# A change to a kernel

A Trainium2 kernel in raw Bass. Each change is traced through the code before it is run; then its result is given, and at the end why.

## The inputs

From the reference program:

~~~python
kernel_name = 'mk_seq_postln_d1_jaxref_r8_0adee2'
~~~

The reference program's inputs, by name, type and shape:

~~~text
L0_attn_x: float32 [4, 1024, 128]
L0_attn_Wq: float32 [128, 128]
L0_attn_Wk: float32 [128, 128]
L0_attn_Wv: float32 [128, 128]
L0_attn_Wo: float32 [128, 128]
L0_attn_Wg1: float32 [128, 8]
L0_attn_Wg2: float32 [8, 128]
L0_attn_ln_w: float32 [128]
L0_attn_ln_b: float32 [128]
L0_ffn_gate_w: float32 [128, 8]
L0_ffn_Wg: float32 [8, 128, 352]
L0_ffn_Wu: float32 [8, 128, 352]
L0_ffn_Wd: float32 [8, 352, 128]
L0_ffn_Sg: float32 [128, 176]
L0_ffn_Su: float32 [128, 176]
L0_ffn_Sd: float32 [176, 128]
~~~

## The kernel

This version passes the check below. Parts that the changes do not touch are left out, as marked.

~~~python
import math
from contextlib import ExitStack
import numpy as np
import concourse.bass as bass
from concourse import mybir
TOKENS, CH, HEADS, HD = 4096, 128, 16, 8
P = 128
H = P // 2
TILES = TOKENS // P
SEQ = 1024
BATCH_TILES = SEQ // P
EPS = 1e-5
U = 4
EXPERTS, TOP, INNER, SHARED = 8, 2, 352, 176
IC = 3
SC = 2
SLOTS = 2 * P
REGION = TOKENS + SLOTS
SLOT_TILES = (TOP * TOKENS + EXPERTS * (SLOTS - 1)) // SLOTS
DUMMY = SLOT_TILES - TOP * TOKENS // SLOTS
ROW = 132
DEST, WEIGHT = 128, 129
R = 4
QUADS = TILES // R
XR, KR, TR, VR, GR, SR = 4, 4, 3, 5, 3, 3
LAST_STEP = TILES + 5
SPLIT_FROM = 10
FINALS, FT = 8, TILES // 8
SUMS_ON_DVE = 4
FINALS_ON_DVE = (6,)
YROWS = TOP * TOKENS + (EXPERTS + DUMMY) * SLOTS
FAR_BELOW = -3.0e38
def constants():
# ... lines 34 to 39 left out
    tab = lambda a: np.tile(a.reshape(BATCH_TILES, P, d).transpose(1, 0, 2), (1, TOKENS // SEQ, 1)).reshape(P, TILES * d)
# ... lines 41 to 44 left out
    parts = {"cos": tab(cos), "sin": tab(sin), "tri": tri, "own": own, "center": center, "identity": np.eye(P),
             "spread": (row[:, None] % 32) // HD == np.arange(4)[None, :],
             "countdown": np.tile(EXPERTS - np.arange(EXPERTS)[None, :], (P, 1)),
             "first": np.tile(np.arange(EXPERTS)[None, :] * REGION, (P, 1)),
             "row": np.arange(P)[:, None],
             "small": np.tile(np.array([[CH * EPS, EPS, -0.5]]), (P, 1))}
# ... lines 51 to 54 left out
def index_constants():
    p = np.arange(P)[:, None, None]
    pairs = (np.arange(TOP)[None, None, :] * TOKENS + np.arange(TILES)[None, :, None] + p * TILES).reshape(P, -1)
    return pairs.astype(np.int32)
def pad_rows():
    rows = np.zeros(((EXPERTS + DUMMY) * SLOTS, ROW), np.int32)
    rows[:, DEST] = TOP * TOKENS + np.arange(len(rows))
    return rows.view(np.float32)
def half_constants():
    r = np.arange(P)
    first = np.where(r[:, None] == 0, np.arange(EXPERTS)[None, :] * REGION, 0)
    return np.concatenate([r[:, None] < r[None, :], np.ones((P, P)), first], 1).astype(np.float16)
_, CONST_AT = constants()
CONST_W = sum(w for _, w in CONST_AT.values())
def build(nc, x, xT, Wqkv, Wg1T, Wg2, Wo, ln, gate_w, Wg, Wu, Wd, Sgu, Sd, consts, halves, indices, pads, out):
    f32, f16, i32, u32 = mybir.dt.float32, mybir.dt.float16, mybir.dt.int32, mybir.dt.uint32
    ALU, ACT, AX = mybir.AluOpType, mybir.ActivationFunctionType, mybir.AxisListType
    ctx = ExitStack()
    with ctx:
        sb = lambda n, s, d=f32: ctx.enter_context(nc.sbuf_tensor(n, s, d))
        ps = lambda n, s, d=f32: ctx.enter_context(nc.psum_tensor(n, s, d))
        sem = lambda n: ctx.enter_context(nc.semaphore(n))
        const_sb = sb("const_sb", [P, CONST_W])
        C = lambda k: const_sb[:, CONST_AT[k][0]:CONST_AT[k][0] + CONST_AT[k][1]]
# ... lines 79 to 93 left out
        router_w_hi = sb("router_w_hi", [P, EXPERTS], f16)
        router_w_lo = sb("router_w_lo", [P, EXPERTS], f16)
        silu_warm = sb("silu_warm", [P, 1])
        x_sb = sb("x_sb", [P, TILES, P])
        x1_rows = sb("x1_rows", [P, TILES, TOP, ROW])
        x1_halves = x1_rows[:, :, :, :].bitcast(f16)
        x1T = sb("x1T", [P, 2, TOKENS], f16)
        xT_ring = sb("xT_ring", [P, XR, P])
        qk = sb("qk", [P, KR, 2 * P])
        roped = sb("roped", [P, KR, 2 * P])
        turned_qk = sb("turned_qk", [P, 2, 2 * P])
        turns = sb("turns", [P, TR, 6 * P])
        v_rows = sb("v_rows", [P, KR, 2, P])
# ... lines 107 to 142 left out
        FFN_LOADS = 16 * (3 + 2 + IC)
# ... lines 144 to 173 left out
        rows = nc.dram_tensor("rows", [(EXPERTS + 1) * REGION, ROW], f32).ap()
        row_halves = rows.bitcast(f16)
        ydram = nc.dram_tensor("ydram", [YROWS, P], f32).ap()
# ... lines 177 to 185 left out
        logits_ps = b_p[:, 3 * P:3 * P + R * EXPERTS]
# ... lines 187 to 221 left out
        bank_p_written = sem("bank_p_written")
# ... lines 223 to 226 left out
        x_summed = sem("x_summed")
        x1_stats = sem("x1_stats")
        x1_moments = sem("x1_moments")
        x1_shift_done = sem("x1_shift_done")
        x1_done = sem("x1_done")
        x1_lo_done = sem("x1_lo_done")
        x1T_loaded = [sem(f"x1T_loaded{k}") for k in range(R)]
        rows_doubled = [sem(f"rows_doubled{k}") for k in range(2)]
        logits_read = sem("logits_read")
        marks_summed = sem("marks_summed")
        countdown_set = sem("countdown_set")
        route_step = sem("route_step")
        choice_marked = sem("choice_marked")
# ... lines 240 to 283 left out
        UPS_IN_STEPS, DOWNS_IN_STEPS = len(up_at), len(down_at)
        def tile(t):
            return 0 <= t < TILES
        def quad_routed(s):
            t = s - 5
            return t // R if tile(t) and t % R == R - 1 else None
        def rank_step(g):
            return R * g + R - 1 + 5 + (2 if g < QUADS - 1 else 1)
        def quad_ranked(s):
            return next((g for g in range(QUADS) if rank_step(g) == s), None)
        def quad_second(s):
            return quad_routed(s - 1) if quad_routed(s - 1) != QUADS - 1 and quad_routed(s) != QUADS - 1 else quad_routed(s)
        def summed(q, n):
            return x_sb[:, FT * q + n, :] if q < SUMS_ON_DVE else sum_banks[q][:, n * P:(n + 1) * P]
        def slot_steps(eng, body, n, after, peel):
            for i in range(peel):
                for j in range(U):
                    body(i, j)
            if peel < n // U:
                with eng.Fori(peel, n // U) as i:
                    for j in range(U):
                        body(i, j)
            for step in range(n // U * U, n + after):
                body(step // U, step % U)
        def exists(t, n=SLOT_TILES):
            return not isinstance(t, int) or 0 <= t < n
        def stage(i, j, lag):
            k = j + lag
            return exists(U * i + k), U * i + k, k % U, i + k // U
        @block.sync
        def _(sp):
# ... lines 315 to 321 left out
            for b in range(4):
                sp.dma_start(x_sb[:, 8 * b:8 * b + 8, :], x[SEQ * b:SEQ * (b + 1), :].rearrange("(t p) c -> p t c", p=P)).then_inc(x_loaded, 16)
            sp.dma_start(rows[EXPERTS * REGION:EXPERTS * REGION + DUMMY * SLOTS, :], pads[EXPERTS * SLOTS:, :]).then_inc(dummy_rows_stored, 16)
            w_down_chunks = w_down[:, :, :].rearrange("p e (c h) -> p e c h", c=IC)
# ... lines 326 to 335 left out
                    for c in range(IC):
                        n = min(P, INNER - c * P)
                        sp.dma_start(w_down_chunks[0:n, :, c, :], Wd[:, c * P:c * P + n, :].rearrange("e i h -> i e h")).then_inc(ffn_loaded, 16)
            def turn_x1(t):
                if not tile(t):
                    return
                sp.wait_ge(x1_lo_done, t + 1)
                sp.dma_start_transpose(x1T[:, :, t * P:(t + 1) * P], x1_halves[:, t, 0, 0:2 * P]).then_inc(x1T_loaded[t % R], 16)
                if t % R == R - 1:
                    quad = x1_halves[:, t + 1 - R:t + 1, :, 0:2 * P]
                    sp.dma_start(quad[:, :, 1, :], quad[:, :, 0, :]).then_inc(rows_doubled[t // R % 2], 16)
            for t in range(XR, TILES):
                sp.wait_ge(turned, t - XR + 1)
                sp.dma_start(xT_ring[:, t % XR, :], xT[:, t * P:(t + 1) * P]).then_inc(xT_loaded[t % XR], 16)
                if t % 2 == 0:
                    load_ffn(t // 2 - XR // 2)
                turn_x1(t - 7)
# ... lines 353 to 366 left out
            def load(i, j):
                t = U * i + j
                at = sp.value_load(tile_list[0:1, bass.ds(2 * t, 1)], min_val=0, max_val=EXPERTS * REGION + (DUMMY - 1) * SLOTS)
                at = sp.snap(at)
                if exists(t - U):
                    sp.wait_ge(expert_up_done[IC - 1], t - U + 1)
                    sp.wait_ge(table_loaded, 16)
                sp.dma_start_transpose(slots_T[:, j, :, :], row_halves[bass.ds(at, SLOTS), 0:2 * P]).then_inc(slots_loaded[j], 16)
                if exists(t - U):
                    sp.wait_ge(y_scattered[j], 32 * i)
                    sp.wait_ge(table_loaded, 16)
                sp.dma_start(slot_meta[:, j, :, :], rows[bass.ds(at, SLOTS), DEST:DEST + 2].rearrange("(b p) w -> p b w", p=P)).then_inc(meta_loaded[j], 16)
# ... lines 379 to 388 left out
            for q in range(FINALS):
# ... lines 390 to 392 left out
                else:
                    sp.wait_ge(normalised, FT * (q + 1 - on_dve))
                sp.dma_start(out[q * FT * P:(q + 1) * FT * P, :].rearrange("(t p) c -> p t c", p=P), x_sb[:, FT * q:FT * q + FT, :]).then_inc(out_stored, 16)
            sp.wait_ge(out_stored, 16 * FINALS)
            for k in range(U):
                sp.wait_ge(y_scattered[k], 32 * ((SLOT_TILES - k + U - 1) // U))
        @block.tensor
        def _(pe):
            pe.wait_ge(weights_loaded, 128)
            def proj(t):
                if not tile(t):
                    return
                pe.wait_ge(xT_loaded[t % XR], 16 * (t // XR + 1))
                if tile(t - 1):
                    pe.wait_ge(v_done, t)
                x_t = xT_ring[:, t % XR, :]
                nc.tensor.matmul(b_in[:, 0:3 * P], x_t, w_raw[:, :], start=True, stop=True).then_inc(projected, 1)
            def turn(t):
                if not tile(t):
                    return
                pe.wait_ge(roped_done, t + 1)
                if tile(t - 1):
                    pe.wait_ge(turns_copied, t); pe.wait_ge(gate_tanh_done, t)
                nc.tensor.matmul(gate_ps, w_gate[:, :], xT_ring[:, t % XR, :], start=True, stop=True)
                nc.tensor.transpose(b_turn[:, 0:P], roped[:, t % KR, P:2 * P], C("identity"))
                nc.tensor.transpose(b_turn[:, P:2 * P], roped[:, t % KR, 0:P], C("identity")).then_inc(turned, 1)
# ... lines 419 to 432 left out
            def products_of(t):
                if not tile(t):
                    return
                pe.wait_ge(v_done, t + 1)
                if tile(t - 1):
                    pe.wait_ge(products_masked, t)
                k = t % KR
                nc.tensor.matmul(products_ps, roped[:, k, P:2 * P], v_rows[:, k, :, :].rearrange("p a n -> p (a n)"), start=True, stop=True).then_inc(products_done, 1)
            def attend(t):
                if not tile(t):
# ... lines 443 to 456 left out
                            scores = masked_energies[:, t % 2, g, P * c + H * j:P * c + H * j + H]
                            mm = nc.tensor.matmul(outT[32 * g:32 * g + 32, H * c:H * c + H], v_spread[:, t % VR, c, 2 * g + j, :], scores,
                                                  start=False, stop=(j == 1), tile_position=(0, 32 * g), skip_group_check=True)
                mm.then_inc(attended, 1)
            def bank_p(s):
                routed = quad_routed(s - 1)
                if not (tile(s - 2) or tile(s - 5) or quad_ranked(s) is not None):
                    return
                if tile(s - 3):
                    pe.wait_ge(x_summed, s - 2)
                if routed is not None:
                    pe.wait_ge(logits_read, routed + 1)
                if quad_ranked(s - 1) is not None:
                    pe.wait_ge(rank_read, quad_ranked(s - 1) + 1)
                last = None
                if s == 5:
                    pe.wait_ge(setup_dve, 6)
                if tile(s - 5):
                    t = s - 5
                    pe.wait_ge(x1T_loaded[t % R], 16 * (t // R + 1))
                    o = logits_ps[:, (t % R) * EXPERTS:(t % R + 1) * EXPERTS]
                    xh, xl = x1T[:, 0, t * P:(t + 1) * P], x1T[:, 1, t * P:(t + 1) * P]
                    nc.tensor.matmul(o, xh, router_w_hi[:, :], start=True, stop=False)
                    nc.tensor.matmul(o, xl, router_w_hi[:, :], start=False, stop=False)
                    last = nc.tensor.matmul(o, xh, router_w_lo[:, :], start=False, stop=True)
                ranked = quad_ranked(s)
                if ranked is not None:
                    pe.wait_ge(choice_marked, ranked + 1)
                    if ranked:
                        pe.wait_ge(marks_summed, ranked)
                    marks = chosen[:, ranked % 2, 0:R, :].rearrange("p t e -> p (t e)")
                    earlier_marks = chosen[:, ranked % 2, R:, :].broadcast_to([P, R, EXPERTS])
                    nc.tensor.matmul(rank_ps, earlier_tokens, marks, start=True, stop=True)
                    for d in range(1, R):
                        nc.tensor.matmul(rank_ps[:, d * EXPERTS:], all_ones, marks[:, 0:(R - d) * EXPERTS], start=False, stop=True, skip_group_check=True)
                    ranks = rank_ps.rearrange("p (t e) -> p t e", e=EXPERTS)
                    nc.tensor.matmul(ranks, all_ones, first_places.unsqueeze(1).broadcast_to([P, R, EXPERTS]), start=False, stop=True, skip_group_check=True)
                    last = nc.tensor.matmul(ranks, all_ones, earlier_marks, start=False, stop=True, skip_group_check=True)
                    if ranked == QUADS - 1:
                        for t in range(R + 1):
                            nc.tensor.matmul(ends_ps, all_ones, chosen[:, ranked % 2, t, :], start=(t == 0), stop=False)
                        last = nc.tensor.matmul(ends_ps, all_ones, first_places, start=False, stop=True)
                if tile(s - 2):
                    pe.wait_ge(gated, s - 1)
                    last = nc.tensor.matmul(projected_out, gated_out[:, s % 2, :], rhs2[:, :], start=True, stop=True)
                last.then_inc(bank_p_written, 1)
            def shared_up(q):
                if q == 0:
                    pe.wait_ge(weights_hi_done, 1); pe.wait_ge(weights_lo_done, 1)
                    pe.wait_ge(weights_padded, 4); pe.wait_ge(ffn_loaded, FFN_LOADS)
                    pe.wait_ge(masked[0], TILES); pe.wait_ge(masked[1], TILES); pe.wait_ge(products_masked, TILES)
                for k in range(R):
                    pe.wait_ge(x1T_loaded[k], 16 * (q + 1))
                for c in range(SC):
                    if q:
                        pe.wait_ge(shared_hidden_done, 2 * q - 1 + c)
                    for gu in range(2):
                        bank = shared_up_banks[2 * gu + c]
                        w, wlo = shared_hi[:, gu, c * P:(c + 1) * P], shared_lo[:, gu, c * P:(c + 1) * P]
                        xh, xl = x1T[:, 0, q * 512:(q + 1) * 512], x1T[:, 1, q * 512:(q + 1) * 512]
                        nc.tensor.matmul(bank, w, xh, start=True, stop=False)
                        nc.tensor.matmul(bank, w, xl, start=False, stop=False)
                        nc.tensor.matmul(bank, wlo, xh, start=False, stop=True).then_inc(shared_up_done if gu else shared_gate_done, 1)
            def shared_down(q):
                k = q % 2
                if q == 0:
                    pe.wait_ge(gate_tanh_done, TILES); pe.wait_ge(turns_copied, TILES)
                if q == 1:
                    pe.wait_ge(gated, TILES)
                pe.wait_ge(shared_hidden_done, 2 * q + 2)
                if q >= 2:
# ... lines 528 to 536 left out
            nc.tensor.matmul(b_p[:, P:2 * P], g1T[:, :], g2[:, :], start=True, stop=True)
            nc.tensor.matmul(b_p[:, 2 * P:3 * P], ln_b_cols[:, :], wo[:, :], start=True, stop=True).then_inc(setup_products, 1)
            proj(1)
            pe.wait_ge(setup_act, 4)
# ... lines 541 to 557 left out
            def expert_of(t):
                return pe.value_load(tile_list[0:1, bass.ds(2 * t + 1, 1)], min_val=0, max_val=EXPERTS - 1)
# ... lines 560 to 586 left out
            pe.wait_ge(table_loaded, 16)
            pe.wait_ge(v_done, TILES)
            owner = [expert_of(0)] + [None] * (U - 1)
            shared_down(QUADS - 1)
# ... lines 591 to 593 left out
            def experts(i, j):
                t = U * i + j
                last_owner = owner[j - 1] if j else (expert_of(t - 1) if exists(t - 1) else None)
                if exists(t):
                    if not (isinstance(t, int) and t == 0):
                        owner[j] = expert_of(t)
                    up(i, j, owner[j])
                down(i, j, -1, last_owner)
            slot_steps(pe, experts, SLOT_TILES, 1, SLOT_TILES // U)
            def group(a, q):
                return a[:, FT * q:FT * q + FT, :].rearrange("p t c -> p (t c)")
# ... lines 605 to 608 left out
            for q in range(SUMS_ON_DVE, FINALS):
                pe.wait_ge(results_loaded[q], 32)
                nc.tensor.matmul(sum_banks[q], C("identity"), group(y0, q), start=False, stop=False, skip_group_check=True)
                nc.tensor.matmul(sum_banks[q], C("identity"), group(y1, q), start=False, stop=True, skip_group_check=True).then_inc(results_summed, 1)
        @block.scalar
        def _(act):
# ... lines 615 to 622 left out
            def silu_qk(t):
                act.wait_ge(projected, t + 1)
                if tile(t - KR):
                    act.wait_ge(cos_done, t - KR + 1); act.wait_ge(sin_done, t - KR + 1)
                nc.scalar.activation(qk[:, t % KR, :], b_in[:, 0:2 * P], ACT.Silu).then_inc(qk_silu_done, 1)
# ... lines 628 to 640 left out
            def queries_copy(t):
                if not tile(t):
                    return
                act.wait_ge(turned, t + 1)
                if tile(t - TR):
                    act.wait_ge(attended, t - TR + 1)
                for j in range(4):
                    nc.scalar.activation(turns[:, t % TR, j * P:(j + 1) * P], b_turn[:, P:2 * P], ACT.Copy, scale=C("spread")[:, j:j + 1])
            def keys_copy(t):
                if not tile(t):
                    return
                nc.scalar.activation(turns[:, t % TR, 4 * P:6 * P], b_turn[:, 0:2 * P], ACT.Copy).then_inc(turns_copied, 1)
                if tile(t - GR):
                    act.wait_ge(gated, t - GR + 1)
                nc.scalar.activation(gate_tanh[:, t % GR, :], gate_ps, ACT.Tanh, scale=0.5).then_inc(gate_tanh_done, 1)
            def squares(t):
                if not tile(t):
                    return
                if tile(t - 1):
                    act.wait_ge(squares_summed, t)
                if tile(t - 2):
                    act.wait_ge(var_eps_done, t - 1)
                nc.scalar.activation(squares_out[:, :], projected_out[:, 0:P], ACT.Square, accum_out=stat[:, t % 2, 0:1]).then_inc(squares_summed, 1)
            def normalise(t):
                if not tile(t):
                    return
                act.wait_ge(x1_shift_done, t + 1)
                for to in (x_sb[:, t, :], x1_halves[:, t, 0, 0:P]):
                    ins = nc.scalar.activation(to, x_plus[:, t % 2, :], ACT.Identity, scale=rstd[:, 1 - t % 2, 1:2], bias=x1_shift[:, t % 2:t % 2 + 1])
                ins.then_inc(x1_done, 1)
            def weigh(g):
                act.wait_ge(gap_done, g + 1)
                nc.scalar.activation(gap_tanh[:, :], gap[:, g % 2, :], ACT.Tanh, scale=0.5).then_inc(gap_tanh_done, 1)
                act.wait_ge(gap_tanh_done, g + 1)
                for c in range(TOP):
                    ins = nc.scalar.activation(x1_rows[:, R * g:R * g + R, c, WEIGHT:WEIGHT + 1], gap_tanh[:, :].unsqueeze(2), ACT.Copy,
                                               scale=(0.5, -0.5)[c], bias=0.5)
                ins.then_inc(weighed, 1)
            def split(e):
                if e < 0:
                    act.wait_ge(ffn_loaded, FFN_LOADS)
                    nc.scalar.activation(shared_hi[:, :, 0:SHARED], shared_staged[:, :, :], ACT.Copy).then_inc(weights_hi_done, 1)
                else:
                    nc.scalar.activation(w_hi[:, e, :, 0:INNER], ffn_staged[:, e, :, :], ACT.Copy).then_inc(weights_hi_done, 1)
            def shared(q):
                for c in range(SC):
                    act.wait_ge(shared_gate_done, 2 * q + c + 1)
                    if q >= 2:
                        act.wait_ge(shared_hidden_done, 2 * (q - 2) + c + 1)
                    elif q == 0 and c == 0:
                        act.wait_ge(attended, TILES)
                    nc.scalar.activation(shared_silu_T[:, q % 2, c, :], shared_up_banks[c], ACT.Silu).then_inc(shared_silu_done, 1)
            act.wait_ge(setup_pool, 4)
# ... lines 694 to 701 left out
            for s in range(LAST_STEP + 1):
                if tile(s - 2):
                    act.wait_ge(bank_p_written, s - 1)
                squares(s - 2)
                keys_copy(s)
# ... lines 707 to 719 left out
            def silu(i, j, c):
                t = U * i + j
                if exists(t - 2) and c == 0:
                    act.wait_ge(hidden_done, t - 1)
                act.wait_ge(expert_up_done[c], t + 1)
                nc.scalar.activation(silu_gate[:, j % 2, c, :], up_banks[j % 2][c][:, 0:SLOTS], ACT.Silu).then_inc(expert_silu_done[c], 1)
            def scale(i, j, lag):
                ok, t, k, r = stage(i, j, lag)
                if not ok:
                    return
                act.wait_ge(expert_y_done, t + 1); act.wait_ge(meta_loaded[k], 16 * (r + 1))
                if exists(t - U):
                    act.wait_ge(y_scattered[k], 32 * r)
                for b in range(2):
                    ins = nc.scalar.activation(scaled_y[:, k, b, :], y_ps[k % 2][:, b * P:(b + 1) * P], ACT.Copy, scale=slot_meta[:, k, b, 1:2])
                ins.then_inc(yscaled[k], 1)
            def experts(i, j):
                if exists(U * i + j):
                    for c in range(IC):
                        silu(i, j, c)
                scale(i, j, -1)
# ... lines 741 to 750 left out
        def _(dve):
# ... lines 752 to 756 left out
            def rope_cos(t):
                if not tile(t):
                    return
                dve.wait_ge(qk_silu_done, t + 1)
                if tile(t - KR):
                    dve.wait_ge(turned, t - KR + 1)
                    dve.wait_ge(products_done, t - KR + 1)
                cos = const_sb[:, CONST_AT["cos"][0] + t * HD:CONST_AT["cos"][0] + (t + 1) * HD].unsqueeze(1).broadcast_to([P, 2 * HEADS, HD])
                nc.vector.tensor_tensor(roped[:, t % KR, :].rearrange("p (h d) -> p h d", d=HD),
                                        qk[:, t % KR, :].rearrange("p (h d) -> p h d", d=HD), cos, ALU.mult).then_inc(cos_done, 1)
            def rope_add(t):
                if not tile(t):
                    return
                dve.wait_ge(cos_done, t + 1); dve.wait_ge(sin_done, t + 1)
                nc.vector.tensor_tensor(roped[:, t % KR, :], roped[:, t % KR, :], turned_qk[:, t % 2, :], ALU.add).then_inc(roped_done, 1)
            def mask(t, r):
                if not tile(t):
                    return
                dve.wait_ge(products_done if r else energies_done, t + 1)
                if tile(t - 2):
                    dve.wait_ge(attended, t - 1)
                tri = C("tri").unsqueeze(1).unsqueeze(1).broadcast_to([P, 2, 4, H])
                nc.vector.tensor_tensor(masked_energies[:, t % 2, 2 * r:2 * r + 2, :].rearrange("p c (b n) -> p c b n", n=H),
                                        b_es[:, 2 * r:2 * r + 2, 0:256].rearrange("p c (b n) -> p c b n", n=H), tri, ALU.mult).then_inc(masked[r], 1)
            def mask_products(t):
                if not tile(t):
                    return
                dve.wait_ge(products_done, t + 1)
                if tile(t - 2):
                    dve.wait_ge(attended, t - 1); dve.wait_ge(state_added, t - 1 - (t - 1) // BATCH_TILES)
                nc.vector.tensor_tensor(products[:, t % 2, :, :], products_ps.rearrange("p (a n) -> p a n", a=2),
                                        C("own").unsqueeze(1).broadcast_to([P, 2, P]), ALU.mult).then_inc(products_masked, 1)
            def gate(t):
                if not tile(t):
                    return
                dve.wait_ge(attended, t + 1); dve.wait_ge(gate_tanh_done, t + 1)
                if tile(t - 2):
                    dve.wait_ge(bank_p_written, t - 1)
                nc.vector.scalar_tensor_tensor(out=gated_out[:, t % 2, :], in0=gate_tanh[:, t % GR, :], scalar=1.0, in1=outT,
                                               op0=ALU.add, op1=ALU.mult).then_inc(gated, 1)
            def add_x(t):
                if not tile(t):
                    return
                if t % R == 0:
                    dve.wait_ge(x_biased, t // R + 1)
                dve.wait_ge(powers_done, t + 1)
                if tile(t - 2):
                    dve.wait_ge(x1_done, t - 1)
                nc.vector.scalar_tensor_tensor(out=x_plus[:, t % 2, :], in0=projected_out[:, P:2 * P], scalar=rstd[:, t % 2, 0:1], in1=x_sb[:, t, :],
                                               op0=ALU.mult, op1=ALU.add).then_inc(x_summed, 1)
            def x1_shifted(t):
                if not tile(t):
                    return
                dve.wait_ge(powers_done, t + 2); dve.wait_ge(x1_moments, t + 1)
                nc.vector.scalar_tensor_tensor(out=x1_shift[:, t % 2:t % 2 + 1], in0=stat[:, 1 - t % 2, 1:2], scalar=-1.0, in1=rstd[:, 1 - t % 2, 1:2],
                                               op0=ALU.mult, op1=ALU.mult).then_inc(x1_shift_done, 1)
            def x_stats(t):
                if not tile(t):
                    return
                dve.wait_ge(x_summed, t + 1)
                nc.vector.bn_stats(moment_parts[:, t % 2, :], x_plus[:, t % 2, :]).then_inc(x1_stats, 1)
            def x_moments(t):
                if not tile(t):
                    return
                dve.wait_ge(x1_stats, t + 1)
                nc.vector.bn_aggr(stat[:, 1 - t % 2, 1:3], moment_parts[:, t % 2, :]).then_inc(x1_moments, 1)
            def rows_lo(t):
                if not tile(t):
                    return
                dve.wait_ge(x1_done, t + 1)
                nc.vector.tensor_tensor(x1_halves[:, t, 0, P:2 * P], x_sb[:, t, :], x1_halves[:, t, 0, 0:P], ALU.subtract).then_inc(x1_lo_done, 1)
            link = [0]
            def route(ins):
                link[0] += 1
                ins.then_inc(route_step, 1)
                dve.wait_ge(route_step, link[0])
            wide = lambda a: a.unsqueeze(2).broadcast_to([P, R, EXPERTS])
            countdown = countdown_ps.unsqueeze(1).broadcast_to([P, R, EXPERTS])
            logits = logits_ps.rearrange("p (t e) -> p t e", e=EXPERTS)
            def choose_first(g):
                dve.wait_ge(bank_p_written, R * g + R - 1 + 5 - 1)
                route(nc.vector.tensor_reduce(top_logits[:, 0, :], logits, AX.X, ALU.max))
                route(nc.vector.tensor_tensor(is_top[:, :, :], logits, wide(top_logits[:, 0, :]), ALU.is_equal))
                route(nc.vector.tensor_tensor(is_top[:, :, :], is_top[:, :, :], countdown, ALU.mult))
                route(nc.vector.tensor_reduce(top_score[:, :], is_top[:, :, :], AX.X, ALU.max))
                route(nc.vector.tensor_tensor(one_hot[:, g % 2, 0, :, :], countdown, wide(top_score[:, :]), ALU.is_equal))
                nc.vector.scalar_tensor_tensor(out=rest_logits[:, :, :], in0=one_hot[:, g % 2, 0, :, :], scalar=FAR_BELOW, in1=logits,
                                               op0=ALU.mult, op1=ALU.add).then_inc(logits_read, 1)
            def choose_second(g):
                dve.wait_ge(logits_read, g + 1)
                route(nc.vector.tensor_reduce(top_logits[:, 1, :], rest_logits[:, :, :], AX.X, ALU.max))
                route(nc.vector.tensor_tensor(is_top[:, :, :], rest_logits[:, :, :], wide(top_logits[:, 1, :]), ALU.is_equal))
                route(nc.vector.tensor_tensor(is_top[:, :, :], is_top[:, :, :], countdown, ALU.mult))
                route(nc.vector.tensor_reduce(top_score[:, :], is_top[:, :, :], AX.X, ALU.max))
                route(nc.vector.tensor_tensor(one_hot[:, g % 2, 1, :, :], countdown, wide(top_score[:, :]), ALU.is_equal))
            def mark(g):
                nc.vector.tensor_tensor(chosen[:, g % 2, 0:R, :], one_hot[:, g % 2, 0, :, :], one_hot[:, g % 2, 1, :, :], ALU.add).then_inc(choice_marked, 1)
                if g >= 2:
                    dve.wait_ge(gap_tanh_done, g - 1)
                nc.vector.tensor_tensor(gap[:, g % 2, :], top_logits[:, 0, :], top_logits[:, 1, :], ALU.subtract).then_inc(gap_done, 1)
                if g < QUADS - 1:
                    dve.wait_ge(choice_marked, g + 1)
                    with nc.allow_low_precision("whole numbers up to 32, exact in either type"):
                        nc.vector.tensor_reduce(chosen[:, 1 - g % 2, R, :], chosen[:, g % 2, :, :].rearrange("p t e -> p e t"), AX.X, ALU.add).then_inc(marks_summed, 1)
            def locate(g):
                dve.wait_ge(bank_p_written, rank_step(g) - 1)
                nc.vector.tensor_tensor(picked_places[:, :, :, :], one_hot[:, g % 2, :, :, :],
                                        rank_ps.rearrange("p (t e) -> p t e", e=EXPERTS).unsqueeze(1).broadcast_to([P, TOP, R, EXPERTS]),
                                        ALU.mult).then_inc(rank_read, 1)
                dve.wait_ge(rank_read, g + 1)
                with nc.allow_low_precision("whole numbers below 2^24, exact in either type"):
                    nc.vector.tensor_reduce(place[:, g, :, :], picked_places[:, :, :, :], AX.X, ALU.add).then_inc(placed, 1)
            def shared_add(q):
                dve.wait_ge(shared_y_done, q + 1); dve.wait_ge(x1_done, R * q + R)
                nc.vector.tensor_tensor(x_sb[:, R * q:R * q + R, :], shared_y[q % 2].rearrange("p (t c) -> p t c", t=R), x_sb[:, R * q:R * q + R, :],
                                        ALU.add).then_inc(shared_added, 1)
            def shared_hidden(q):
                if q == 0:
                    dve.wait_ge(attended, TILES)
                for c in range(SC):
                    dve.wait_ge(shared_up_done, 2 * q + c + 1); dve.wait_ge(shared_silu_done, 2 * q + c + 1)
                    if q >= 2 and c == 0:
                        dve.wait_ge(shared_y_done, q - 1)
                    nc.vector.tensor_tensor(shared_hidden_T[:, q % 2, c, :], shared_silu_T[:, q % 2, c, :],
                                            shared_up_banks[2 + c], ALU.mult).then_inc(shared_hidden_done, 1)
            def split_lo(e):
                dve.wait_ge(weights_hi_done, e + 2)
                if e < 0:
                    nc.vector.tensor_tensor(shared_lo[:, :, 0:SHARED], shared_staged[:, :, :], shared_hi[:, :, 0:SHARED], ALU.subtract).then_inc(weights_lo_done, 1)
                else:
                    nc.vector.tensor_tensor(w_lo[:, e, :, 0:INNER], ffn_staged[:, e, :, :], w_hi[:, e, :, 0:INNER], ALU.subtract).then_inc(weights_lo_done, 1)
            table_link = [0]
            def table():
                def chain(ins):
                    table_link[0] += 1
                    ins.then_inc(table_step, 1)
                    dve.wait_ge(table_step, table_link[0])
                dve.wait_ge(bank_p_written, LAST_STEP - 1)
                chain(nc.vector.tensor_copy(base[:, :], ends_ps))
                nc.vector.tensor_copy(ends[:, :], base[:, :]).then_inc(table_made, 1)
                chain(nc.vector.tensor_tensor(pair_counts[:, :], base[:, :], C("first"), ALU.subtract))
                chain(nc.vector.tensor_scalar(counts_up[:, :], pair_counts[:, :], float(SLOTS - 1), None, ALU.add))
                chain(nc.vector.tensor_scalar(tiles_int[:, :], counts_up[:, :], SLOTS.bit_length() - 1, None, ALU.logical_shift_right))
                chain(nc.vector.tensor_copy(tile_sums[0][:, :], tiles_int[:, :]))
# ... lines 901 to 921 left out
            nc.vector.tensor_copy(countdown_ps, C("countdown")).then_inc(countdown_set, 1)
            nc.vector.tensor_copy(router_w_hi[:, :], router_w[:, :]).then_inc(setup_dve, 1)
            dve.wait_ge(setup_dve, 4); dve.wait_ge(countdown_set, 1)
            nc.vector.tensor_tensor(router_w_lo[:, :], router_w[:, :], router_w_hi[:, :], ALU.subtract).then_inc(setup_dve, 1)
            nc.vector.memset(chosen[:, :, :, :], 0.0).then_inc(setup_dve, 1)
            nc.vector.memset(w_hi_rows[:, :, INNER:], 0.0).then_inc(weights_padded, 1)
# ... lines 928 to 930 left out
            dve.wait_ge(indices_loaded, 16); dve.wait_ge(setup_pool, 4)
            nc.vector.tensor_copy(x1_rows[:, :, :, DEST:DEST + 1].bitcast(i32), destinations[:, :].rearrange("p (t c) -> p t c", c=TOP).unsqueeze(3)).then_inc(destinations_set, 1)
            for s in range(LAST_STEP + 1):
                for r in range(2):
# ... lines 935 to 938 left out
                if quad_ranked(s) is not None or quad_routed(s) is not None or quad_second(s) is not None:
                    dve.wait_ge(squares_summed, min(s - 1, TILES))
                if quad_ranked(s) is not None:
                    locate(quad_ranked(s))
# ... lines 943 to 968 left out
            def hidden(i, j, c):
                t = U * i + j
                dve.wait_ge(expert_silu_done[c], t + 1)
                if c == 0 and exists(t - 2):
                    dve.wait_ge(expert_y_done, t - 1)
                ins = nc.vector.tensor_tensor(hidden_T[:, j % 2, c, :], silu_gate[:, j % 2, c, :], up_banks[j % 2][c][:, SLOTS:], ALU.mult)
                if c == IC - 1:
                    ins.then_inc(hidden_done, 1)
            shared_add(QUADS - 1)
            def experts(i, j):
                for c in range(IC):
                    hidden(i, j, c)
            slot_steps(dve, experts, SLOT_TILES, 0, 2)
            def final_scale(q):
                cols = slice(FT * q, FT * q + FT)
                dve.wait_ge(final_recip, q + 1)
                if q not in FINALS_ON_DVE:
                    nc.vector.scalar_tensor_tensor(out=final_shift[:, cols], in0=final_mean_var[:, cols, 0], scalar=-1.0, in1=final_inverse[:, cols],
                                                   op0=ALU.mult, op1=ALU.mult).then_inc(final_rstd, 1)
                    return
                for n in range(FT):
                    t = FT * q + n
                    nc.vector.tensor_scalar(x_sb[:, t, :], summed(q, n), final_mean_var[:, t, 0:1], final_inverse[:, t:t + 1],
                                            ALU.subtract, ALU.mult).then_inc(normalised_by_dve, 1)
            for q in range(FINALS):
                if q < SUMS_ON_DVE:
                    a, b = FT * q, FT * (q + 1)
                    dve.wait_ge(results_loaded[q], 32)
                    nc.vector.tensor_tensor(x_sb[:, a:b, :], x_sb[:, a:b, :], y0[:, a:b, :], ALU.add).then_inc(first_added, 1)
                    dve.wait_ge(first_added, q + 1)
                    nc.vector.tensor_tensor(x_sb[:, a:b, :], x_sb[:, a:b, :], y1[:, a:b, :], ALU.add).then_inc(second_added, 1)
                    dve.wait_ge(second_added, q + 1)
                else:
# ... lines 1002 to 1012 left out
        def _(pool):
# ... lines 1014 to 1018 left out
            nc.gpsimd.memset(x1_rows[:, :, :, P:], 0.0).then_inc(setup_pool, 1)
            pool.wait_ge(weights_loaded, 128)
            def rope_sin(t):
                if not tile(t):
                    return
                pool.wait_ge(qk_silu_done, t + 1)
                if tile(t - 2):
                    pool.wait_ge(roped_done, t - 1)
                sin = const_sb[:, CONST_AT["sin"][0] + t * HD:CONST_AT["sin"][0] + (t + 1) * HD].rearrange("p (s d) -> p s d", s=2)
                sin = sin.unsqueeze(1).broadcast_to([P, 2 * HEADS, 2, HD // 2])
                swapped = bass.AP(qk, offset=(t % KR) * 2 * P + HD // 2, ap=[[KR * 2 * P, P], [HD, 2 * HEADS], [-(HD // 2), 2], [1, HD // 2]])
                nc.gpsimd.tensor_tensor(turned_qk[:, t % 2, :].rearrange("p (h s d) -> p h s d", s=2, d=HD // 2), swapped, sin, ALU.mult).then_inc(sin_done, 1)
            def add_state(t):
                if not tile(t) or (t + 1) % BATCH_TILES == 0:
                    return
                pool.wait_ge(products_masked, t + 1)
                if tile(t + 1 - SR):
                    pool.wait_ge(attended, t + 2 - SR)
                to = states[:, (t + 1) % SR, :]
                if t % BATCH_TILES == 0:
                    nc.gpsimd.tensor_copy(to, products[:, t % 2, 0, :]).then_inc(state_added, 1)
                else:
                    pool.wait_ge(state_added, t - t // BATCH_TILES)
                    nc.gpsimd.tensor_tensor(to, states[:, t % SR, :], products[:, t % 2, 0, :], ALU.add).then_inc(state_added, 1)
            def powers(s):
                if not (tile(s - 2) or tile(s - 3)):
                    return
                if tile(s - 2):
                    pool.wait_ge(squares_summed, s - 1)
                if tile(s - 3):
                    pool.wait_ge(x1_moments, s - 2)
                if tile(s - 5):
                    pool.wait_ge(x1_done, s - 4)
                small = C("small")
                nc.gpsimd.tensor_tensor(var_eps[:, :], bass.AP(stat, offset=3 * (s % 2), ap=[[6, P], [2, 2]]), small[:, 0:2], ALU.add).then_inc(var_eps_done, 1)
                pool.wait_ge(var_eps_done, s - 1)
                nc.gpsimd.tensor_tensor(rstd[:, s % 2, :], var_eps[:, :], small[:, 2:3].broadcast_to([P, 2]), ALU.pow).then_inc(powers_done, 1)
            def scatter(t, c):
                if t % R == 0 and c == 1:
                    pool.wait_ge(rows_doubled[t // R % 2], 16 * (t // R // 2 + 1))
                if t % R == 0 and c == 0:
                    pool.wait_ge(placed, t // R + 1); pool.wait_ge(weighed, t // R + 1); pool.wait_ge(destinations_set, 1)
                    pool.wait_ge(x1_lo_done, t + R)
                nc.gpsimd.indirect_dma_start(out=rows, out_offset=bass.IndirectOffsetOnAxis(ap=place[:, t // R, c, t % R:t % R + 1], axis=0),
                                             in_=x1_rows[:, t, c, :], in_offset=None).then_inc(rows_scattered[t % R], 16)
            def bias(g):
                if g == 0:
                    pool.wait_ge(x_loaded, 64); pool.wait_ge(setup_act, 4)
                xq = x_sb[:, R * g:R * g + R, :]
                nc.gpsimd.tensor_tensor(xq, xq, bias_row[:, :].unsqueeze(1).broadcast_to([P, R, P]), ALU.add).then_inc(x_biased, 1)
# ... lines 1069 to 1086 left out
            def scatter_results(j, n):
                pool.wait_ge(table_made, 1); pool.wait_ge(yscaled[j], n)
                for b in range(2):
                    nc.gpsimd.indirect_dma_start(out=ydram, out_offset=bass.IndirectOffsetOnAxis(ap=slot_meta[:, j, b, 0:1].bitcast(u32), axis=0),
                                                 in_=scaled_y[:, j, b, :], in_offset=None).then_inc(y_scattered[j], 16)
# ... lines 1092 to 1097 left out
            for q in range(FINALS):
                cols = slice(FT * q, FT * q + FT)
                pool.wait_ge(final_moments, FT * (q + 1))
                nc.gpsimd.tensor_tensor(final_var[:, cols], final_mean_var[:, cols, 1],
                                        small[:, 1:2].broadcast_to([P, FT]), ALU.add).then_inc(final_var_eps, 1)
                pool.wait_ge(final_var_eps, q + 1)
                nc.gpsimd.tensor_tensor(final_inverse[:, cols], final_var[:, cols], small[:, 2:3].broadcast_to([P, FT]), ALU.pow).then_inc(final_recip, 1)
def kernel(**inputs):
# ... lines 1106 to 1119 left out
    for name, array in data.items():
        array = _np.ascontiguousarray(array)
        arrays["in_" + name] = array
        args[name] = nc.dram_tensor("in_" + name, array.shape, _mybir.dt.from_np(array.dtype), kind="ExternalInput").ap()
    out = nc.dram_tensor("out_0", (TOKENS, CH), _mybir.dt.float32, kind="ExternalOutput").ap()
# ... lines 1125 to 1128 left out
~~~

## The check

Each version is built for the chip and then run in the instruction-level simulator with its race detector on. The run must end, and the outputs must be finite and agree with the reference within bounds. A version can fail by a data race, a semaphore race, a deadlock, NaN or inf, wrong values, a read of memory that it has not written, or a refusal by the build. The simulator fills memory that was never written with NaN and refuses most reads of bytes that still belong to an earlier tile.

## Change 1, to the kernel above

~~~diff
--- before.py
+++ after.py
@@ -97,7 +97,8 @@
         x_sb = sb("x_sb", [P, TILES, P])
         x1_rows = sb("x1_rows", [P, TILES, TOP, ROW])
         x1_halves = x1_rows[:, :, :, :].bitcast(f16)
-        x1T = sb("x1T", [P, 2, TOKENS], f16)
+        x1T = sb("x1T", [P, TILES, 2, P], f16)
+        x1_quad = sb("x1_quad", [P, 2, R, 2, P], f16)
         xT_ring = sb("xT_ring", [P, XR, P])
         qk = sb("qk", [P, KR, 2 * P])
         roped = sb("roped", [P, KR, 2 * P])
@@ -230,7 +231,7 @@
         x1_shift_done = sem("x1_shift_done")
         x1_done = sem("x1_done")
         x1_lo_done = sem("x1_lo_done")
-        x1T_loaded = [sem(f"x1T_loaded{k}") for k in range(R)]
+        x1T_loaded = [sem(f"x1T_loaded{k}") for k in range(2)]
         rows_doubled = [sem(f"rows_doubled{k}") for k in range(2)]
         logits_read = sem("logits_read")
         marks_summed = sem("marks_summed")
@@ -339,11 +340,13 @@
             def turn_x1(t):
                 if not tile(t):
                     return
-                sp.wait_ge(x1_lo_done, t + 1)
-                sp.dma_start_transpose(x1T[:, :, t * P:(t + 1) * P], x1_halves[:, t, 0, 0:2 * P]).then_inc(x1T_loaded[t % R], 16)
                 if t % R == R - 1:
-                    quad = x1_halves[:, t + 1 - R:t + 1, :, 0:2 * P]
-                    sp.dma_start(quad[:, :, 1, :], quad[:, :, 0, :]).then_inc(rows_doubled[t // R % 2], 16)
+                    g = t // R
+                    sp.wait_ge(x1_lo_done, t + 1)
+                    both = x1_quad[:, g % 2, :, :, :].rearrange("p t a n -> p t (a n)")
+                    sp.dma_start_transpose(x1T[:, R * g:R * g + R, :, :].rearrange("p t a n -> p (t a) n"), both.rearrange("p t n -> p (t n)")).then_inc(x1T_loaded[g % 2], 16)
+                    for c in range(TOP):
+                        sp.dma_start(x1_halves[:, R * g:R * g + R, c, 0:2 * P], both).then_inc(rows_doubled[g % 2], 16)
             for t in range(XR, TILES):
                 sp.wait_ge(turned, t - XR + 1)
                 sp.dma_start(xT_ring[:, t % XR, :], xT[:, t * P:(t + 1) * P]).then_inc(xT_loaded[t % XR], 16)
@@ -460,7 +463,7 @@
                 mm.then_inc(attended, 1)
             def bank_p(s):
                 routed = quad_routed(s - 1)
-                if not (tile(s - 2) or tile(s - 5) or quad_ranked(s) is not None):
+                if not (tile(s - 2) or quad_routed(s) is not None or quad_ranked(s) is not None):
                     return
                 if tile(s - 3):
                     pe.wait_ge(x_summed, s - 2)
@@ -471,14 +474,15 @@
                 last = None
                 if s == 5:
                     pe.wait_ge(setup_dve, 6)
-                if tile(s - 5):
-                    t = s - 5
-                    pe.wait_ge(x1T_loaded[t % R], 16 * (t // R + 1))
-                    o = logits_ps[:, (t % R) * EXPERTS:(t % R + 1) * EXPERTS]
-                    xh, xl = x1T[:, 0, t * P:(t + 1) * P], x1T[:, 1, t * P:(t + 1) * P]
-                    nc.tensor.matmul(o, xh, router_w_hi[:, :], start=True, stop=False)
-                    nc.tensor.matmul(o, xl, router_w_hi[:, :], start=False, stop=False)
-                    last = nc.tensor.matmul(o, xh, router_w_lo[:, :], start=False, stop=True)
+                if quad_routed(s) is not None:
+                    g = quad_routed(s)
+                    pe.wait_ge(x1T_loaded[g % 2], 16 * (g // 2 + 1))
+                    for t in range(R * g, R * g + R):
+                        o = logits_ps[:, (t % R) * EXPERTS:(t % R + 1) * EXPERTS]
+                        xh, xl = x1T[:, t, 0, :], x1T[:, t, 1, :]
+                        nc.tensor.matmul(o, xh, router_w_hi[:, :], start=True, stop=False)
+                        nc.tensor.matmul(o, xl, router_w_hi[:, :], start=False, stop=False)
+                        last = nc.tensor.matmul(o, xh, router_w_lo[:, :], start=False, stop=True)
                 ranked = quad_ranked(s)
                 if ranked is not None:
                     pe.wait_ge(choice_marked, ranked + 1)
@@ -505,15 +509,14 @@
                     pe.wait_ge(weights_hi_done, 1); pe.wait_ge(weights_lo_done, 1)
                     pe.wait_ge(weights_padded, 4); pe.wait_ge(ffn_loaded, FFN_LOADS)
                     pe.wait_ge(masked[0], TILES); pe.wait_ge(masked[1], TILES); pe.wait_ge(products_masked, TILES)
-                for k in range(R):
-                    pe.wait_ge(x1T_loaded[k], 16 * (q + 1))
+                pe.wait_ge(x1T_loaded[q % 2], 16 * (q // 2 + 1))
                 for c in range(SC):
                     if q:
                         pe.wait_ge(shared_hidden_done, 2 * q - 1 + c)
                     for gu in range(2):
                         bank = shared_up_banks[2 * gu + c]
                         w, wlo = shared_hi[:, gu, c * P:(c + 1) * P], shared_lo[:, gu, c * P:(c + 1) * P]
-                        xh, xl = x1T[:, 0, q * 512:(q + 1) * 512], x1T[:, 1, q * 512:(q + 1) * 512]
+                        xh, xl = x1T[:, R * q:R * q + R, 0, :], x1T[:, R * q:R * q + R, 1, :]
                         nc.tensor.matmul(bank, w, xh, start=True, stop=False)
                         nc.tensor.matmul(bank, w, xl, start=False, stop=False)
                         nc.tensor.matmul(bank, wlo, xh, start=False, stop=True).then_inc(shared_up_done if gu else shared_gate_done, 1)
@@ -665,7 +668,10 @@
                 if not tile(t):
                     return
                 act.wait_ge(x1_shift_done, t + 1)
-                for to in (x_sb[:, t, :], x1_halves[:, t, 0, 0:P]):
+                if t % R == 0 and t >= 2 * R:
+                    act.wait_ge(x1T_loaded[t // R % 2], 16 * (t // R // 2))
+                    act.wait_ge(rows_doubled[t // R % 2], 32 * (t // R // 2))
+                for to in (x_sb[:, t, :], x1_quad[:, t // R % 2, t % R, 0, :]):
                     ins = nc.scalar.activation(to, x_plus[:, t % 2, :], ACT.Identity, scale=rstd[:, 1 - t % 2, 1:2], bias=x1_shift[:, t % 2:t % 2 + 1])
                 ins.then_inc(x1_done, 1)
             def weigh(g):
@@ -824,7 +830,7 @@
                 if not tile(t):
                     return
                 dve.wait_ge(x1_done, t + 1)
-                nc.vector.tensor_tensor(x1_halves[:, t, 0, P:2 * P], x_sb[:, t, :], x1_halves[:, t, 0, 0:P], ALU.subtract).then_inc(x1_lo_done, 1)
+                nc.vector.tensor_tensor(x1_quad[:, t // R % 2, t % R, 1, :], x_sb[:, t, :], x1_quad[:, t // R % 2, t % R, 0, :], ALU.subtract).then_inc(x1_lo_done, 1)
             link = [0]
             def route(ins):
                 link[0] += 1
@@ -1054,11 +1060,9 @@
                 pool.wait_ge(var_eps_done, s - 1)
                 nc.gpsimd.tensor_tensor(rstd[:, s % 2, :], var_eps[:, :], small[:, 2:3].broadcast_to([P, 2]), ALU.pow).then_inc(powers_done, 1)
             def scatter(t, c):
-                if t % R == 0 and c == 1:
-                    pool.wait_ge(rows_doubled[t // R % 2], 16 * (t // R // 2 + 1))
                 if t % R == 0 and c == 0:
                     pool.wait_ge(placed, t // R + 1); pool.wait_ge(weighed, t // R + 1); pool.wait_ge(destinations_set, 1)
-                    pool.wait_ge(x1_lo_done, t + R)
+                    pool.wait_ge(rows_doubled[t // R % 2], 32 * (t // R // 2 + 1))
                 nc.gpsimd.indirect_dma_start(out=rows, out_offset=bass.IndirectOffsetOnAxis(ap=place[:, t // R, c, t % R:t % R + 1], axis=0),
                                              in_=x1_rows[:, t, c, :], in_offset=None).then_inc(rows_scattered[t % R], 16)
             def bias(g):
~~~

### Trace

1. The hunks, in the diff's order.
- `x1T` becomes `[P, TILES, 2, P]` f16 (same bytes). New `x1_quad` `[P, 2, R, 2, P]` f16 adds 2·4·2·128·2 = 4096 bytes per partition.
- `x1T_loaded` shrinks from four semaphores to two.
- `turn_x1` works once per quad: one transpose of `[128, 1024]`, then two copies into `x1_halves`, each adding 16 to `rows_doubled[g % 2]`.
- `bank_p` has its early-return test changed: `tile(s - 5)` becomes `quad_routed(s) is not None`.
- The routing matmuls in `bank_p` run for four tiles at once.
- `shared_up` waits on one semaphore and reads strided moving operands.
- `normalise` gains two waits and writes `x1_quad`.
- `rows_lo` reads and writes `x1_quad`.
- `scatter` drops two waits and gains `rows_doubled ≥ 32 * (t // R // 2 + 1)`.

2. Transpose layout. Previously `x1T[p, a, t*128 + n]` received `x1_halves[n, t, 0, a*128 + p]`. Now `both` flattens to 1024 columns in the order (t, a, n), and the output is `p (t a) n`. Block 2t+a of the source lands in block 2t+a of the destination, so `x1T[:, t, 0, :]` is the high half and `x1T[:, t, 1, :]` the low half. The dtype is 2-byte, the destination is SBUF, and the issuer is SP, which the Trainium skill's DMA page requires of a plain transpose (HWDGE only). The layout matches its readers.

3. Can `x1_quad` be overwritten while still being read? Slot g % 2 is first reused by g = 2 (t = 8). ACT then executes `act.wait_ge(x1T_loaded[0], 16)` and `act.wait_ge(rows_doubled[0], 32)`, the full counts for one transpose and two copies of g = 0. For g = 7 (t = 28) the values are 48 and 96 on index 1, after g = 1, 3, 5. DVE's `rows_lo` follows `x1_done` of the same tile, so it inherits these waits. Closed.

4. Two DMAs share `rows_doubled[k]`. Can 32·n be met by a mixture? The next quad of that parity needs `x1_lo_done`, which needs ACT past its wait for 32·n, so no later copy is in flight. The Trainium skill's DMA page says only a full count proves that data landed; 32 from two DMAs is reached only when both are complete. Closed for `scatter` too: g = 0 waits for 32, g = 6 for 128.

5. Who writes `x1_rows` before the scatter? Columns 0..127 as f32 come from the two copies (c = 0 and 1), columns from `P` up from the Pool memset, and DEST and WEIGHT from DVE and ACT. The removed `x1_lo_done` wait is implied by SP's `sp.wait_ge(x1_lo_done, t + 1)` before the copies. Closed.

6. `shared_up`'s new moving operand is `[128, 4, 128]` with unit inner step, 512 columns, legal for one bank. Whether the builder matches it against the shape of `bank` is not visible, and no verdict is rested on that. The single wait `16 * (q // 2 + 1)` covers quad q on its parity semaphore.

7. The early return in `bank_p`. Does every step still increment `bank_p_written`? Consumers use absolute step counts: `choose_first` waits for `R * g + R - 1 + 5 - 1`, `locate` for `rank_step(g) - 1`, and `table` for `LAST_STEP - 1`. `LAST_STEP` is 32 + 5 = 37. All of them assume one increment at each s from 2 to 37, so that the count after step s is s − 1.

8. Run it by hand. For s = 2..33, `tile(s - 2)` holds: 32 increments, value 32 after s = 33. In a middle trip, g = 3 is routed at s = 20 and `choose_first(3)` waits for 19, which is met.
- s = 34: `tile(32)` is false. `quad_routed(34)` has t = 29, 29 % 4 = 1, giving None. `rank_step(6)` = 24 + 3 + 5 + 2 = 34, so quad 6 is ranked. Value 33.
- s = 35: `tile(33)` is false. t = 30, 30 % 4 = 2, giving None. `rank_step(7)` = 28 + 3 + 5 + 1 = 37, so no quad is ranked. The function returns, with no increment.
- s = 36: t = 31, 31 % 4 = 3, quad 7 is routed. Value 34.
- s = 37: quad 7 is ranked. Value 35 if it runs.
In the old code `tile(s - 5)` held at s = 35 with t = 30, and that step supplied the missing increment.

9. Follow the shortage. `choose_first(7)` waits `dve.wait_ge(bank_p_written, 28 + 3 + 5 - 1)`, which is 35. After s = 36 the value is 34. The next increment is at s = 37, but there PE first executes `pe.wait_ge(choice_marked, ranked + 1)`, which is 8. The eighth `choice_marked` comes from `mark(7)`, which is on DVE's queue and needs quad 7's one-hot choices from `choose_first(7)`. DVE waits for PE and PE waits for DVE.

10. Could another line supply the count? The printed increments of `bank_p_written` are only `last.then_inc(bank_p_written, 1)`; the setup products increment `setup_products`. The diff changes none of the consumers' numbers. Even if the circle were broken, `locate(7)` waits for 36 and `table` for 36 while the total reaches 35. The deadlock is independent of the schedule.

11. Earlier failures? The steps before s = 35 keep their counts. ACT's `bank_p_written ≥ s - 1` is needed only while `tile(s - 2)`, up to 32. At s = 8 PE waits for the transpose of quad 0, which depends on `rows_lo(3)` and hence on projections from s ≤ 6; no circle follows. The 4 KiB of extra space cannot be totalled from the printed allocations.

12. Forecast: steps 3 to 5 leave the new ring ordered. The decisive fault is the skipped step s = 35, which leaves `bank_p_written` one short for quad 7, so PE and DVE wait on each other on every schedule. The remaining doubt is a build refusal over space or operand shape. The expected outcome is a hang near the end of the first phase.

Verdict before the run: it deadlocks (chance of passing: 3 in 100).

### Result

The version deadlocked.

~~~text
DeadlockException: Deadlock detected!
simulate(): machine quiescent with 20 timeline(s) still parked — deadlock:
  core 0 I-10683: parked on SemWait { wait: SyncWait { sync_type: semaphore, id: 151, ant_name: Some("placed"), wait_mode: sem_ge_imm, wait_value: Some(8), wait_reg: None }, receive_overhead_ns: 8 }
  core 0 I-165: parked on SemWait { wait: SyncWait { sync_type: semaphore, id: 154, ant_name: Some("table_made"), wait_mode: sem_ge_imm, wait_value: Some(1), wait_reg: None }, receive_overhead_ns: 0 }
  core 0 I-2834: parked on SemWait { wait: SyncWait { sync_type: semaphore, id: 142, ant_name: Some("logits_read"), wait_mode: sem_ge_imm, wait_value: Some(8), wait_reg: None }, receive_overhead_ns: 12 }
  core 0 I-8058: parked on SemWait { wait: SyncWait { sync_type: semaphore, id: 147, ant_name: Some("gap_done"), wait_mode: sem_ge_imm, wait_value: Some(8), wait_reg: None }, receive_overhead_ns: 8 }
  core 0 I-9677: parked on SemWait { wait: SyncWait { sync_type: semaphore, id: 127, ant_name: Some("bank_p_written"), wait_mode: sem_ge_imm, wait_value: Some(35), wait_reg: None }, receive_overhead_ns: 7 }
[cut]
~~~

## Trying a fix

Steps 8 and 9 hold: DVE's `choose_first(7)` is parked on `bank_p_written` 35, while PE at s = 37 is parked already on `logits_read` 8, ahead of `choice_marked`. The early return lost one increment. Tile 30's last routing matmul can supply it, leaving every consumer's count alone.

~~~diff
--- before.py
+++ after.py
@@ -479,4 +479,6 @@
                     pe.wait_ge(x1T_loaded[g % 2], 16 * (g // 2 + 1))
                     for t in range(R * g, R * g + R):
+                        if t == TILES - 1:
+                            last.then_inc(bank_p_written, 1)
                         o = logits_ps[:, (t % R) * EXPERTS:(t % R + 1) * EXPERTS]
                         xh, xl = x1T[:, t, 0, :], x1T[:, t, 1, :]
~~~

The count is 33 after s = 34, 34 at tile 30's last matmul inside s = 36, 35 at tile 31's, and 36 after s = 37, so `choose_first(7)`, `locate(7)` and `table` are met. No printed wait acts on 34, and the two increments sit on different matmuls. Batching by quad stays. The remaining risk is a race in the later phases that the deadlock hid, or a left-out reader of the old layout. Chance of passing: 88 in 100.

The patched version passed the check.

The run confirms the balanced count: all printed waits are met, with no race found; the patched version was not run on a chip. The patch cures the fault and gives up none of the batching, but ties the makeup increment to tile `TILES - 1`. "Steps 8 and 9 hold" is too wide: step 9's "there PE first executes" `choice_marked` is false, as `pe.wait_ge(logits_read, routed + 1)` stands before it.

## Why change 1 failed

The rule comes from the code: `bank_p_written` is consumed as a step number minus one, so by the time a step's results are read, the count has to include one increment for each step from 2 on. Before the change, `tile(s - 5)` at s = 35 (t = 30) protected this. A chip would hang too (not run): the hang guide of the Trainium skill lists unsatisfiable semaphore waits as a cause.

The trace in hindsight. The forecast of a deadlock was right, and step 8 decided it.

Step 9 is false in "there PE first executes `pe.wait_ge(choice_marked, ranked + 1)`": at s = 37 `quad_routed(36)` is 7, so the wait on `logits_read` comes before it. The circle stands, closed by `logits_read` instead of `choice_marked`.

The first run settles the build doubts of steps 6, 11 and 12: the version was accepted and ran. Step 11's space doubt and step 6's shape of `bank` rested on unprinted lines. The patched version passed with the quad-wide transpose, the two copies and the new waits kept, which agrees with steps 2 to 5.

To carry over. When a change narrows the steps on which a shared semaphore is incremented, recount every wait that derives its value from the step number, especially in the tail steps where the other conditions for incrementing have ended.
